# A change to a kernel

A Trainium2 kernel in raw Bass. Each change is traced through the code before it is run; then its result is given, and at the end why.

## The inputs

From the reference program:

~~~python
kernel_name = 'mk_pixart_seq_d4_seqx_r8_1edab1'
~~~

The reference program's inputs, by name, type and shape:

~~~text
x: float32 [16, 128, 128]
cond_1024: float32 [16, 128]
ctx_1024: float32 [16, 77, 128]
mask_BxS2_bf1: bool [16, 77]
mask_SxS_bk0: bool [128, 128]
L0_xcond_adaLN_W: float32 [128, 1152]
L0_xcond_adaLN_b: float32 [1152]
L0_xcond_norm1_w: float32 [128]
L0_xcond_qkv_W: float32 [128, 384]
L0_xcond_attn_out_W: float32 [128, 128]
L0_xcond_normc_w: float32 [128]
L0_xcond_cq_W: float32 [128, 128]
L0_xcond_ck_W: float32 [128, 128]
L0_xcond_cv_W: float32 [128, 128]
L0_xcond_co_W: float32 [128, 128]
L0_xcond_norm2_w: float32 [128]
L0_xcond_mlp_W1: float32 [128, 512]
L0_xcond_mlp_b1: float32 [512]
L0_xcond_mlp_W2: float32 [512, 128]
L0_xcond_mlp_b2: float32 [128]
L1_xcond_Wq: float32 [128, 128]
L1_xcond_bq: float32 [128]
L1_xcond_Wkv: float32 [128, 256]
L1_xcond_bkv: float32 [256]
L1_xcond_Wp: float32 [128, 128]
L1_xcond_bp: float32 [128]
L1_xcond_Wss_q: float32 [128, 256]
L1_xcond_bss_q: float32 [256]
L1_xcond_Wss_kv: float32 [128, 256]
L1_xcond_bss_kv: float32 [256]
L2_xcond_ada_w: float32 [128, 768]
L2_xcond_ada_b: float32 [768]
L2_xcond_qkv_w: float32 [128, 384]
L2_xcond_qkv_b: float32 [384]
L2_xcond_self_o_w: float32 [128, 128]
L2_xcond_self_o_b: float32 [128]
L2_xcond_norm2_g: float32 [128]
L2_xcond_norm2_b: float32 [128]
L2_xcond_q_w: float32 [128, 128]
L2_xcond_q_b: float32 [128]
L2_xcond_kv_w: float32 [128, 256]
L2_xcond_kv_b: float32 [256]
L2_xcond_cross_o_w: float32 [128, 128]
L2_xcond_cross_o_b: float32 [128]
L2_xcond_mlp_w1: float32 [128, 512]
L2_xcond_mlp_b1: float32 [512]
L2_xcond_mlp_w2: float32 [512, 128]
L2_xcond_mlp_b2: float32 [128]
L3_xcond_ln_gamma: float32 [128]
L3_xcond_ln_beta: float32 [128]
L3_xcond_Wq: float32 [128, 128]
L3_xcond_Wk: float32 [128, 128]
L3_xcond_Wv: float32 [128, 128]
L3_xcond_router_W: float32 [384, 3]
L3_xcond_router_b: float32 [3]
L3_xcond_e_w1: float32 [3, 384, 256]
L3_xcond_e_b1: float32 [3, 256]
L3_xcond_e_w2: float32 [3, 256, 128]
L3_xcond_e_b2: float32 [3, 128]
L3_xcond_gate_w1: float32 [384, 128]
L3_xcond_gate_b1: float32 [128]
L3_xcond_gate_w2: float32 [128, 128]
L3_xcond_gate_b2: float32 [128]
L3_xcond_out_w: float32 [128, 128]
L3_xcond_out_b: float32 [128]
~~~

## The kernel

This version passes the check below. Parts that the changes do not touch are left out, as marked.

~~~python
from contextlib import ExitStack
import numpy as np
import concourse.bass as bass
from concourse import mybir
F32 = mybir.dt.float32
BF16 = mybir.dt.bfloat16
U8 = mybir.dt.uint8
ACT = mybir.ActivationFunctionType
ALU = mybir.AluOpType
AX = mybir.AxisListType.X
B, T, D, C = 16, 128, 128, 77
H, HD = 16, 8
GB = 4
NS = 2
ITERS = B // (GB * NS)
N = GB * T
# ... lines 17 to 50 stand in the diff
       dict(kw=C, q="wq1", k="wkv1", v=None, bq="bq1", bk="bk1", o="wp1", row=R_P1, gate=None),
       dict(kw=T, q="qkv2", k=1, v=2, bq="qb2", bk="kb2", o="so2", row=R_S2, gate=3),
       dict(kw=C, q="q2", k="kv2", v=None, bq="cq2", bk="ck2", o="co2", row=R_C2, gate=None)]
KBLK = [W_AT["qkv0"] + 1, W_AT["ck0"], W_AT["wkv1"], W_AT["qkv2"] + 1, W_AT["kv2"]]
VBLK = [W_AT["qkv0"] + 2, W_AT["cv0"], W_AT["wkv1"] + 1, W_AT["qkv2"] + 2, W_AT["kv2"] + 1]
def norm_parts(k):
    return [(f"l{k}", "stat"), (f"l{k}", "apply"), (f"l{k}", "t")]
X3_PARTS = ["q", "k", "v", "s", "pt", "ev", "lg", "lt"] + [f"h{c}" for c in range(7)] + ["e0", "e1", "e2", "rt", "g", "y"]
BETWEEN = [
# ... lines 60 to 68 left out
JOBS = NAT * NS * GB
def merge(k, s_att, between, s_bet, first, last):
    out, done = [], 0
    for i in range(4 * GB):
        out.append(("A", (k * NS + s_att) * GB + i // 4, i % 4))
        upto = len(between) * (i - first + 1) // (last - first + 1) if first <= i <= last else (
            len(between) if i > last else 0)
        while done < upto:
# ... lines 77 to 87 stand in the diff
        for _job in ([_u[1] + "a", _u[1] + "b"] if _u in (("p0", "q"), ("p0", "k")) else [_u[1]]):
            LIN_AT[(_u[0], _s, _job)] = _n
            _n += 1
LIN_JOBS = _n
assert LIN_JOBS % 2 == 0
# ... lines 93 to 97 left out
GATED = ["o0", "o1", "m0", "o3", "m1", "x3"]
GATED_ORDER = [(u[0], s) for kind, u, s in UNITS if kind == "B" and u[1] == "y" and u[0] in GATED]
def norm_turn(it, k, s):
    return it * len(LN_ORDER) + LN_ORDER.index((k, s)) + 1
def gated_turn(it, st, s):
    return it * len(GATED_ORDER) + GATED_ORDER.index((st, s)) + 1
def job_turn(it, j, part=0, per=1):
    return it * (JOBS * per) + j * per + part + 1
def job_of(j):
# ... lines 107 to 113 stand in the diff
        def sb(name, shape, dt=F32):
            return ctx.enter_context(nc.sbuf_tensor(name, shape, dt))
        def ps(name, shape, dt=F32):
            return ctx.enter_context(nc.psum_tensor(name, shape, dt))
        def sem(name):
            return ctx.enter_context(nc.semaphore(name))
        lin = ps("lin", [128, 2, 512])
        sco = ps("sco", [128, 2, 512])
        sct = ps("sct", [128, 2, 512])
        avp = ps("avp", [128, 512])
        mtp = ps("mtp", [128, 1024], BF16)
        W = sb("W", [128, NW, 128])
        Wrot = sb("Wrot", [128, 2, 128])
        col = sb("col", [128, NCOL])
        rw = sb("rw", [128, 3, 3])
        rb = sb("rb", [3, 1])
        condT = sb("condT", [128, B])
        scondT = sb("scondT", [128, B])
        modv = sb("modv", [128, 21, B])
        tab = sb("tab", [128, NT, B])
        cosT = sb("cosT", [128, T])
        sinT = sb("sinT", [128, T])
        ident = sb("ident", [128, 128])
        identb = sb("identb", [128, 128], BF16)
        rowb = sb("rowb", [128, NR, 128], BF16)
        oneb = sb("oneb", [128, 512], BF16)
        ind48 = sb("ind48", [128, H])
        indb = sb("indb", [128, H, 128], BF16)
        onesp = sb("onesp", [128, 4, 32])
        mqk8 = sb("mqk8", [128, T], U8)
        mkq8 = sb("mkq8", [128, T], U8)
        mc8 = sb("mc8", [1, B * C], U8)
        mqk = sb("mqk", [128, T], BF16)
# ... lines 147 to 155 stand in the diff
            gbc.append(sb(f"gbc{s}", [128, GB, NG * 128]))
            tabg.append(sb(f"tabg{s}", [128, NT, GB]))
            mcg.append(sb(f"mcg{s}", [128, GB, C], BF16))
            mv.append(sb(f"mv{s}", [128, GB, 2]))
            bst.append(sb(f"bst{s}", [128, GB, 6]))
            rstd.append(sb(f"rstd{s}", [128, 2, GB]))
            xn.append(sb(f"xn{s}", [128, GB, D]))
            hT.append(sb(f"hT{s}", [128, N]))
            qT.append(sb(f"qT{s}", [128, N]))
            qb.append(sb(f"qb{s}", [128, N], BF16))
            kT.append(sb(f"kT{s}", [128, N]))
            Vp.append(sb(f"Vp{s}", [128, GB, H, 32]))
# ... lines 168 to 192 stand in the diff
        silu_done = sem("silu_done")
# ... lines 194 to 200 stand in the diff
        lin_free = [sem(f"lin_free{i}") for i in range(2)]
        ln_bn, ln_stats, ln_eps, ln_rstd, ln_xn = (sem(n) for n in ("ln_bn", "ln_stats", "ln_eps", "ln_rstd", "ln_xn"))
        rope_parts, rope_q, rope_k, qb_ready = (sem(n) for n in ("rope_parts", "rope_q", "rope_k", "qb_ready"))
        kbd_ready, kbb_ready = sem("kbd_ready"), sem("kbb_ready")
        s_full, s_free, m_ready, mhi_ready, m_split, mt_full, mt_ready = (sem(n) for n in (
            "s_full", "s_free", "m_ready", "mhi_ready", "m_split", "mt_full", "mt_ready"))
        st_full, st_free, av_full, rden_ready, av_free = (sem(n) for n in (
            "st_full", "st_free", "av_full", "rden_ready", "av_free"))
# ... lines 209 to 215 stand in the diff
            return W[:, a, :] if n == 1 else W[:, a:a + n, :]
        def c_(name, k=0):
            a = C_AT[name] + k
            return col[:, a:a + 1]
        def hold(eng):
            eng.nop(nofuse=True)
        def lin_ready(eng, it, st, s, job):
            eng.wait_ge(lin_full[lin_bank(st, s, job)], lin_turn(it, st, s, job))
        def lin_taken(eng, it, st, s, job):
            eng.wait_ge(lin_free[lin_bank(st, s, job)], lin_turn(it, st, s, job) + 1)
            hold(eng)
        def lin_ap(st, s, job, p=128):
            return lin[0:p, lin_bank(st, s, job), :]
        def diag(s, kw):
            v = Vp[s][0:kw]
            return bass.AP(tensor=v.tensor, offset=v.offset, ap=[list(v.ap[0]), [128, 16], [40, 4], [1, 8]])
        def res_ready(eng, it, st, s):
            before = {"l0": None, "l1": "o0", "l2": "o1", "l3": "m0", "l5": "o2", "l6": "o3", "l7": "o4", "l8": "m1"}[st]
            if before in GATED:
                eng.wait_ge(x_ready, gated_turn(it, before, s))
            elif before:
                lin_taken(eng, it, before, s, "y")
# ... lines 238 to 263 stand in the diff
                    base = it * (NS * GB) + s * GB
# ... lines 265 to 277 stand in the diff
                t = C if k == 4 else 128
                eps = 1e-6 if k in (5, 6, 7) else 1e-5
                pool.wait_ge(ln_stats, norm_turn(it, k, s))
                hold(pool)
                nc.gpsimd.tensor_scalar(rstd[s][0:t, 0, :], mv[s][0:t, :, 1], eps, None, ALU.add).then_inc(ln_eps, 1)
# ... lines 283 to 285 left out
            def keys(it, j, half):
# ... lines 287 to 296 left out
                nc.gpsimd.tensor_tensor(kbd[:, j % 3, h0:h0 + 8, 0:kw], k.broadcast_to([128, 8, kw]),
                                        hm[:, h0:h0 + 8].broadcast_to([128, 8, kw]), ALU.mult).then_inc(kbd_ready, 1)
            with pool.Fori(0, ITERS) as it:
                for kind, u, s in UNITS:
# ... lines 301 to 304 left out
                    elif kind == "A" and s in (0, 2) and u + 2 < JOBS:
                        keys(it, u + 2, s // 2)
                    elif kind == "B" and u[1] == "stat":
# ... lines 308 to 315 stand in the diff
                nc.scalar.activation(dst, src, ACT.Identity, **kw).then_inc(lin_free[lin_bank(st, s, job)], 1)
            def norm(it, k, s):
                st, t = f"l{k}", (C if k == 4 else 128)
                lin_ready(act, it, st, s, "t")
                src = lin_ap(st, s, "t")
                dst = hid[s][:, 5, :] if k == 4 else hT[s][:]
                for b in range(GB):
                    i = nc.scalar.activation(dst[:, b * t:(b + 1) * t], src[:, b * t:(b + 1) * t], ACT.Identity,
                                             bias=tabg[s][:, 2 * k + 1, b:b + 1], scale=tabg[s][:, 2 * k, b:b + 1])
                i.then_inc(lin_free[lin_bank(st, s, "t")], 1)
            def project(it, a, s, part):
                A, st = ATT[a], f"p{a}"
                if a > 0 and part != "v":
                    dst, n, bias = (qT, N, A["bq"]) if part == "q" else (kT, GB * A["kw"], A["bk"])
# ... lines 330 to 342 left out
            def mlp(it, k, s, c):
                st = f"m{k}"
                lin_ready(act, it, st, s, f"h{c}")
                nc.scalar.activation(hid[s][:, c, :], lin_ap(st, s, f"h{c}"), ACT.Gelu_apprx_tanh,
                                     bias=c_("m10" if k == 0 else "m12", c)).then_inc(
                                         lin_free[lin_bank(st, s, f"h{c}")], 1)
            def mixture(it, s, part):
# ... lines 350 to 352 left out
                elif part == "s":
# ... lines 354 to 358 left out
                    i.then_inc(lin_free[lin_bank(st, s, "s")], 1)
# ... lines 360 to 366 left out
                elif part[0] == "h":
                    c = int(part[1:])
                    lin_ready(act, it, st, s, part)
                    for b in range(GB):
                        i = nc.scalar.activation(hid[s][:, c, b * T:(b + 1) * T],
                                                 lin_ap(st, s, part)[:, b * T:(b + 1) * T],
                                                 ACT.Silu, bias=tabg[s][:, T_ANCHOR + c, b:b + 1])
                    i.then_inc(lin_free[lin_bank(st, s, part)], 1)
                elif part == "rt":
                    copy_out(it, st, s, "rt", oT[s][:], lin_ap(st, s, "rt"))
                elif part == "g":
                    lin_ready(act, it, st, s, "g")
                    nc.scalar.activation(hid[s][:, 5, :], lin_ap(st, s, "g"), ACT.Sigmoid).then_inc(
                        lin_free[lin_bank(st, s, "g")], 1)
            with act.Fori(0, ITERS) as it:
                for kind, u, s in UNITS:
                    if kind == "START":
                        for j, half in ((0, 0), (0, 1), (1, 0)):
                            narrow(it, j, half)
                    elif kind == "A":
                        if s == 0 and u + 1 < JOBS:
                            narrow(it, u + 1, 1)
                        exps(it, u, s)
                        if s == 3 and u + 2 < JOBS:
                            narrow(it, u + 2, 0)
                    elif kind == "B":
# ... lines 393 to 405 left out
        def _(dve):
            v = nc.vector
            n_setup = [0]
            def chain(i):
                n_setup[0] += 1
                i.then_inc(setup_dve, 1)
                dve.wait_ge(setup_dve, n_setup[0])
            v.memset(rowb[:], 0.0).then_inc(lin_free[0], 1)
            for s in range(NS):
                v.memset(mcg[s][:], 0.0)
            v.memset(rden[:], 0.0).then_inc(lin_free[1], 1)
            v.memset(oneb[:], 1.0).then_inc(s_free, 2)
# ... lines 418 to 436 stand in the diff
                    for r, nm in enumerate(("g2", "b2") if k == 6 else ("gam", "bet")):
                        v.tensor_copy(tab[:, 2 * k + r, :], c_(nm).broadcast_to([128, B]))
                    continue
                shift, scale, wcol = site
                w = c_(wcol) if wcol else 1.0
                v.tensor_scalar(tab[:, 2 * k, :], modv[:, scale, :], 1.0, w, ALU.add, ALU.mult)
# ... lines 443 to 469 stand in the diff
                if k != 4:
                    res_ready(dve, it, f"l{k}", s)
                for b in range(GB):
                    i = v.bn_stats(bst[s][0:t, b, :], src[0:t, b, :])
                i.then_inc(ln_bn, 1)
                dve.wait_ge(ln_bn, norm_turn(it, k, s))
                hold(dve)
                for b in range(GB):
                    i = v.bn_aggr(mv[s][0:t, b, :], bst[s][0:t, b, :])
# ... lines 479 to 485 stand in the diff
                    i = v.tensor_scalar((ctxs if k == 4 else xn)[s][0:t, b, :], src[0:t, b, :], mv[s][0:t, b, 0:1],
                                        rstd[s][0:t, 1, b:b + 1], ALU.subtract, ALU.mult)
                i.then_inc(ln_xn, 1)
            def values(it, a, s):
                st, kw = f"p{a}", ATT[a]["kw"]
                lin_ready(dve, it, st, s, "v")
                v.tensor_copy(diag(s, kw), lin_ap(st, s, "v", kw).rearrange(
                    "p (c h d) -> p c h d", h=4, d=8)).then_inc(lin_free[lin_bank(st, s, "v")], 1)
            def project(it, a, s, part):
# ... lines 495 to 498 left out
                if a == 0:
                    r, dst, done = (0, qT, rope_q) if part == "q" else (1, kT, rope_k)
                    for u, (job, tbl) in enumerate(((part + "a", cosT), (part + "b", sinT))):
                        lin_ready(dve, it, st, s, job)
                        v.tensor_tensor(t1[s][:, 2 * r + u, :].rearrange("p (b t) -> p b t", b=GB),
                                        lin_ap(st, s, job).rearrange("p (b t) -> p b t", b=GB),
                                        tbl[:].unsqueeze(1).broadcast_to([128, GB, T]), ALU.mult).then_inc(
# ... lines 506 to 508 left out
                    v.tensor_tensor(dst[s][:], t1[s][:, 2 * r, :], t1[s][:, 2 * r + 1, :], ALU.add).then_inc(done, 1)
                if part == "q":
# ... lines 511 to 514 left out
                    v.tensor_copy(qb[s][:], qT[s][:]).then_inc(qb_ready, 1)
# ... lines 516 to 521 left out
            def split(it, j):
# ... lines 523 to 525 left out
                v.tensor_tensor(mhl[:, 32:48], mx[:], mhl[:, 0:16], ALU.subtract).then_inc(m_split, 1)
# ... lines 527 to 529 left out
            def normalise(it, j):
                _, s, b = job_of(j)
                n = job_turn(it, j)
                dve.wait_ge(av_full, n)
                v.reciprocal(rden[:], avp[:, T:2 * T]).then_inc(rden_ready, 1)
                dve.wait_ge(rden_ready, n)
                v.tensor_tensor(oT[s][:, b * T:(b + 1) * T], avp[:, 0:T], rden[:], ALU.mult).then_inc(av_free, 1)
            def add_result(it, st, s, gate):
                lin_ready(dve, it, st, s, "y")
                y = lin_ap(st, s, "y").rearrange("p (b d) -> p b d", b=GB)
                free = lin_free[lin_bank(st, s, "y")]
                if gate is None:
                    v.tensor_tensor(xs[s][:], xs[s][:], y, ALU.add).then_inc(free, 1)
# ... lines 543 to 550 stand in the diff
                if part == "q":
                    lin_ready(dve, it, st, s, "q")
                    v.tensor_copy(qT[s][:], lin_ap(st, s, "q")).then_inc(lin_free[lin_bank(st, s, "q")], 1)
                elif part == "v":
                    lin_ready(dve, it, st, s, "v")
                    v.tensor_copy(hid[s][0:C, 6, :], lin_ap(st, s, "v", C)).then_inc(lin_free[lin_bank(st, s, "v")], 1)
                elif part == "s":
                    lin_ready(dve, it, st, s, "s")
# ... lines 559 to 561 left out
                    v.tensor_scalar(mx3[s][:, 1, :], mx3[s][:, 0, :], -float(D) ** -0.5, None,
                                    ALU.mult).then_inc(x3_neg, 1)
                elif part == "pt":
                    lin_taken(dve, it, st, s, "s")
                    v.tensor_reduce(mx3[s][:, 2, :], xn[s][:, :, 0:C], AX, ALU.add).then_inc(x3_sum, 1)
# ... lines 567 to 569 left out
                    v.tensor_tensor(xn[s][:, :, 0:C], xn[s][:, :, 0:C],
                                    mx3[s][:, 3, :].unsqueeze(2).broadcast_to([128, GB, C]), ALU.mult).then_inc(x3_p, 1)
                    lin_ready(dve, it, st, s, "pt")
                    v.tensor_copy(oT[s][0:C, :], lin_ap(st, s, "pt", C)).then_inc(lin_free[lin_bank(st, s, "pt")], 1)
                elif part == "lt":
# ... lines 575 to 578 left out
                    v.tensor_tensor(pr3[s][:, 0], lt, mx3[s][:, 0, :].unsqueeze(2).broadcast_to([128, GB, 3]),
                                    ALU.subtract).then_inc(lin_free[lin_bank(st, s, "lt")], 1)
                elif part == "h2":
                    dve.wait_ge(r3_exp, one)
                    v.tensor_reduce(mx3[s][:, 1, :], pr3[s][:, 1], AX, ALU.add).then_inc(r3_sum, 1)
                    dve.wait_ge(r3_sum, one)
                    v.reciprocal(mx3[s][:, 2, :], mx3[s][:, 1, :]).then_inc(r3_rec, 1)
                    dve.wait_ge(r3_rec, one)
                    v.tensor_tensor(pr3[s][:, 2], pr3[s][:, 1], mx3[s][:, 2, :].unsqueeze(2).broadcast_to([128, GB, 3]),
# ... lines 588 to 598 stand in the diff
                        if e == 0:
                            i = v.tensor_scalar(xn[s][:, b, :], src[:, b * D:(b + 1) * D], p, None, ALU.mult)
                        else:
                            i = v.scalar_tensor_tensor(out=xn[s][:, b, :], in0=src[:, b * D:(b + 1) * D], scalar=p,
                                                       in1=xn[s][:, b, :], op0=ALU.mult, op1=ALU.add)
                    i.then_inc(lin_free[lin_bank(st, s, part)], 1)
                elif part == "y":
                    lin_taken(dve, it, st, s, "g")
                    add_result(it, st, s, hid[s][:, 5, :].rearrange("p (b d) -> p b d", b=GB))
            with dve.Fori(0, ITERS) as it:
                for kind, u, s in UNITS:
# ... lines 610 to 625 left out
                    elif kind == "B":
# ... lines 627 to 634 left out
                        elif st[0] in "om" and part == "y":
                            if st == "o0":
                                dve.wait_ge(g_in_s[s], it * 16 + 16)
                            g = gate_of.get(st)
                            add_result(it, st, s, None if g is None else gbc[s][:, :, g * 128:(g + 1) * 128])
                        elif st == "x3":
                            mixture(it, s, part)
# ... lines 642 to 662 stand in the diff
                i.then_inc(lin_full[lin_bank(st, s, job)], 1)
            def linear(it, st, s, job, parts, n, m=128):
                take(it, st, s, job)
                for c, (w, a) in enumerate(parts):
                    i = mm(lin_ap(st, s, job, m)[:, 0:n], w, a, start=(c == 0), stop=(c == len(parts) - 1))
                give(st, s, job, i)
            def tokens(it, st, s, job, src, wts, bias=None, t=T):
# ... lines 670 to 709 left out
            def scores(it, j, g):
                a, s, b = job_of(j)
                kw = ATT[a]["kw"]
                if b == 0 and g == 0:
                    pe.wait_ge(qb_ready, nth(it, a, s, NAT))
# ... lines 715 to 763 left out
            def outproj(it, a, s):
                pe.wait_ge(av_free, job_turn(it, (a * NS + s) * GB + GB - 1) + 1)
                tokens(it, f"o{a}", s, "y", [oT[s][:]], [wblk(ATT[a]["o"])], ATT[a]["row"])
            def mlp(it, k, s, part):
                st = f"m{k}"
                w1, w2 = ("m10", "m20") if k == 0 else ("m12", "m22")
# ... lines 770 to 778 left out
            def mixture(it, s, part):
# ... lines 780 to 814 left out
                elif part == "lt":
                    lin_taken(pe, it, st, s, "lg")
                    take(it, st, s, "lt")
                    hold(pe)
                    for b in range(GB):
                        i = nc.tensor.transpose(lin_ap(st, s, "lt")[:, 3 * b:3 * b + 3], lgT[s][:, b * T:(b + 1) * T],
                                                ident[0:3, 0:3])
                    give(st, s, "lt", i)
# ... lines 823 to 829 stand in the diff
                    for r in range(2):
                        lin_taken(pe, it, st, s, f"h{2 * e + r}")
# ... lines 832 to 839 stand in the diff
                elif part == "g":
                    lin_taken(pe, it, st, s, "h6")
                    tokens(it, st, s, "g", [hid[s][:, 6, :]], [wblk("g2")], R_GATE)
                elif part == "y":
                    lin_taken(pe, it, st, s, "rt")
                    tokens(it, st, s, "y", [oT[s][:]], [wblk("ow3")], R_OUT)
# ... lines 846 to 851 stand in the diff
                    elif kind == "A":
                        if s == 3 and u + 1 < JOBS:
# ... lines 854 to 864 left out
                    elif kind == "END":
                        av(it, JOBS - 1, 0)
                        av(it, JOBS - 1, 1)
# ... lines 868 to 875 stand in the diff
                            project(it, k, s, part)
                        elif st[0] == "o":
# ... lines 878 to 882 left out
def shape_constants():
# ... lines 884 to 891 left out
    onesp = np.zeros((128, 4, 32), np.float32)
# ... lines 893 to 895 left out
    return np.ascontiguousarray(cos), np.ascontiguousarray(sin), np.eye(128, dtype=np.float32), ind, onesp, hmask
def kernel(**inputs):
# ... lines 898 to 900 left out
    cos, sin, ident, ind, onesp, hmask = shape_constants()
    def blocks(w):
        r, c = w.shape[0] // 128, w.shape[1] // 128
        return w.reshape(r, 128, c, 128).transpose(1, 0, 2, 3).reshape(128, r * c, 128)
    e1, e2 = a["L3_xcond_e_w1"], a["L3_xcond_e_w2"]
    parts = {"ada0": a["L0_xcond_adaLN_W"], "qkv0": a["L0_xcond_qkv_W"], "ao0": a["L0_xcond_attn_out_W"],
             "cq0": a["L0_xcond_cq_W"], "ck0": a["L0_xcond_ck_W"], "cv0": a["L0_xcond_cv_W"],
             "co0": a["L0_xcond_co_W"], "m10": a["L0_xcond_mlp_W1"], "m20": a["L0_xcond_mlp_W2"],
             "wq1": a["L1_xcond_Wq"], "wkv1": a["L1_xcond_Wkv"], "wp1": a["L1_xcond_Wp"],
             "ssq": a["L1_xcond_Wss_q"], "sskv": a["L1_xcond_Wss_kv"], "ada2": a["L2_xcond_ada_w"],
# ... lines 911 to 927 stand in the diff
    modb = np.concatenate([b0[[0, 1, 3, 4, 6, 7]], a["L1_xcond_bss_q"].reshape(2, 128),
                           a["L1_xcond_bss_kv"].reshape(2, 128), b2[[0, 1, 3, 4]],
                           a["L3_xcond_e_b1"].reshape(6, 128), a["L3_xcond_gate_b1"].reshape(1, 128)])
    cparts = {"modb": modb, "n1": a["L0_xcond_norm1_w"], "nc": a["L0_xcond_normc_w"], "n2": a["L0_xcond_norm2_w"],
              "g2": a["L2_xcond_norm2_g"], "b2": a["L2_xcond_norm2_b"], "gam": a["L3_xcond_ln_gamma"],
              "bet": a["L3_xcond_ln_beta"], "bq1": a["L1_xcond_bq"], "bk1": a["L1_xcond_bkv"][:128],
              "bv1": a["L1_xcond_bkv"][128:], "qb2": a["L2_xcond_qkv_b"][:128], "kb2": a["L2_xcond_qkv_b"][128:256],
              "vb2": a["L2_xcond_qkv_b"][256:], "cq2": a["L2_xcond_q_b"], "ck2": a["L2_xcond_kv_b"][:128],
              "cv2": a["L2_xcond_kv_b"][128:], "m10": a["L0_xcond_mlp_b1"], "m12": a["L2_xcond_mlp_b1"]}
# ... lines 937 to 943 stand in the diff
    rb = np.ascontiguousarray(a["L3_xcond_router_b"].reshape(3, 1))
    m2, mc = a["mask_SxS_bk0"], a["mask_BxS2_bf1"]
# ... lines 946 to 952 stand in the diff
    nc = bacc.Bacc("TRN2", target_bir_lowering=False, num_devices=1)
    ins, args = {}, []
    for name, arr in arrays:
        ins[f"in_{name}"] = arr
        dt = U8 if arr.dtype == bool else mybir.dt.from_np(arr.dtype)
        args.append(nc.dram_tensor(f"in_{name}", arr.shape, dt, kind="ExternalInput").ap())
    out = nc.dram_tensor("out", (T, B, D), F32, kind="ExternalOutput").ap()
    build(nc, *args, out)
    r = run_bass_kernel_spmd(nc, [ins], core_ids=[0])
    return np.ascontiguousarray(r.results[0]["out"].transpose(1, 0, 2))
~~~

## The check

Each version is built for the chip and then run in the instruction-level simulator with its race detector on. The run must end, and the outputs must be finite and agree with the reference within bounds. A version can fail by a data race, a semaphore race, a deadlock, NaN or inf, wrong values, a read of memory that it has not written, or a refusal by the build. The simulator fills memory that was never written with NaN and refuses most reads of bytes that still belong to an earlier tile.

## Change 1, to the kernel above

~~~diff
--- before.py
+++ after.py
@@ -17,34 +17,36 @@
 NC = GB * C
 HALF = T // 2
 BIG = 2.0 ** 100
-W_PARTS = [("ada0", 9), ("ssq", 2), ("sskv", 2), ("ada2", 6), ("qkv0", 3), ("ao0", 1), ("cq0", 1), ("ck0", 1), ("cv0", 1), ("co0", 1), ("m10", 4),
-           ("m20", 4), ("wq1", 1), ("wkv1", 2), ("wp1", 1), ("qkv2", 3),
-           ("so2", 1), ("q2", 1), ("kv2", 2), ("co2", 1), ("m12", 4), ("m22", 4), ("q3", 1), ("k3", 1),
-           ("v3", 1), ("e1", 18), ("e2", 6), ("g1", 3), ("g2", 1), ("ow3", 1)]
-W_AT, _n = {}, 0
-for _name, _k in W_PARTS:
-    W_AT[_name] = _n
-    _n += _k
-NW = _n
+S_PARTS = [("ada0", 9), ("ssq", 2), ("sskv", 2), ("ada2", 6), ("e1a", 6), ("g1a", 1)]
+W_PARTS = [("qkv0", 3), ("wp1", 1), ("so2", 1), ("co2", 1), ("ck0", 1), ("cv0", 1), ("ao0", 1), ("cq0", 1),
+           ("co0", 1), ("wkv1", 2), ("m10", 4), ("m20", 4), ("wq1", 1), ("qkv2", 3), ("q2", 1), ("kv2", 2),
+           ("m12", 4), ("m22", 4), ("q3", 1), ("k3", 1), ("v3", 1), ("e1", 12), ("e2", 6), ("g1", 2), ("g2", 1),
+           ("ow3", 1)]
+NW_FIRST = 8
+def block_table(parts):
+    at, n = {}, 0
+    for name, k in parts:
+        at[name] = n
+        n += k
+    return at, n
+S_AT, NSW = block_table(S_PARTS)
+W_AT, NW = block_table(W_PARTS)
 C_PARTS = [("modb", 21), ("n1", 1), ("nc", 1), ("n2", 1), ("g2", 1), ("b2", 1), ("gam", 1), ("bet", 1),
            ("bq1", 1), ("bk1", 1), ("bv1", 1), ("qb2", 1), ("kb2", 1), ("vb2", 1), ("cq2", 1), ("ck2", 1),
            ("cv2", 1), ("m10", 4), ("m12", 4), ("hmask", 16)]
-C_AT, _n = {}, 0
-for _name, _k in C_PARTS:
-    C_AT[_name] = _n
-    _n += _k
-NCOL = _n
+C_AT, NCOL = block_table(C_PARTS)
 T_ANCHOR, T_COND, NT = 18, 25, 26
-MODS = ([(W_AT["ada0"] + c, 0) for c in (0, 1, 3, 4, 6, 7)] + [(W_AT["ssq"] + c, 1) for c in (0, 1)]
-        + [(W_AT["sskv"] + c, 1) for c in (0, 1)] + [(W_AT["ada2"] + c, 1) for c in (0, 1, 3, 4)]
-        + [(W_AT["e1"] + 6 * e + 4 + r, 0) for e in range(3) for r in range(2)] + [(W_AT["g1"] + 2, 0)])
+MODS = ([(S_AT["ada0"] + c, 0) for c in (0, 1, 3, 4, 6, 7)] + [(S_AT["ssq"] + c, 1) for c in (0, 1)]
+        + [(S_AT["sskv"] + c, 1) for c in (0, 1)] + [(S_AT["ada2"] + c, 1) for c in (0, 1, 3, 4)]
+        + [(S_AT["e1a"] + c, 0) for c in range(6)] + [(S_AT["g1a"], 0)])
 NORMS = [(0, 1, "n1"), (2, 3, "nc"), (4, 5, "n2"), (7, 6, None), (9, 8, None), (10, 11, None), None,
          (12, 13, None), None]
-GATES = [(W_AT["ada0"] + 2, 0), (W_AT["ada0"] + 5, 0), (W_AT["ada0"] + 8, 0), (W_AT["ada2"] + 2, 1),
-         (W_AT["ada2"] + 5, 1)]
+GATES = [(S_AT["ada0"] + 2, 0), (S_AT["ada0"] + 5, 0), (S_AT["ada0"] + 8, 0), (S_AT["ada2"] + 2, 1),
+         (S_AT["ada2"] + 5, 1)]
 NG = len(GATES)
 R_M0, R_P1, R_S2, R_C2, R_M2, R_OUT, R_GATE, R_E = 0, 1, 2, 3, 4, 5, 6, 7
 NR = 10
+FOLDED = [(R_P1, "bv1", "wp1"), (R_S2, "vb2", "so2"), (R_C2, "cv2", "co2")]
 NLN, NAT = 9, 5
 ATT = [dict(kw=T, q="qkv0", k=1, v=2, bq=None, bk=None, o="ao0", row=None, gate=0),
        dict(kw=C, q="cq0", k="ck0", v="cv0", bq=None, bk=None, o="co0", row=None, gate=1),
@@ -77,11 +79,24 @@
             out.append(("B", between[done], s_bet))
             done += 1
     return out
+def weave(a, b):
+    out, done = [], 0
+    for i, u in enumerate(b):
+        while done < len(a) * (i + 1) // len(b):
+            out.append(a[done])
+            done += 1
+        out.append(u)
+    return out
 UNITS = [("B", u, 0) for u in BETWEEN[0]] + [("START", None, None)]
+F0, F1, L1, F2, L2, F3, L3 = 2, 3, 10, 3, 10, 3, 15
+LATE = 28
 for _k in range(NAT):
-    UNITS += merge(_k, 0, BETWEEN[_k], 1, 0 if _k == 0 else 3, 10)
-    UNITS += merge(_k, 1, BETWEEN[_k + 1], 0, 3, 10 if _k + 1 < NAT else 15)
-UNITS += [("END", None, None)] + [("B", u, 1) for u in BETWEEN[NAT]]
+    UNITS += merge(_k, 0, BETWEEN[_k], 1, F0 if _k == 0 else F1, L1)
+    if _k + 1 < NAT:
+        UNITS += merge(_k, 1, BETWEEN[_k + 1], 0, F2, L2)
+    else:
+        UNITS += merge(_k, 1, BETWEEN[NAT][:-LATE], 0, F3, L3)
+UNITS += [("END", None, None)] + weave([("B", u, 0) for u in BETWEEN[NAT][-LATE:]], [("B", u, 1) for u in BETWEEN[NAT]])
 LIN_AT, _n = {}, 0
 for _kind, _u, _s in UNITS:
     if _kind == "B" and _u[1] not in ("stat", "apply"):
@@ -107,7 +122,7 @@
     return j // (NS * GB), j // GB % NS, j % GB
 def nth(it, k, s, kinds, b=0, per=1):
     return it * (kinds * NS * per) + (k * NS + s) * per + b + 1
-def build(nc, x_in, ctx_in, ctxT_in, condT_in, w_in, col_in, row_in, rw_in, rb_in, gb_in, mqk_in, mkq_in,
+def build(nc, x_in, ctx_in, ctxT_in, condT_in, ws_in, w_in, col_in, vcol_in, row_in, rw_in, rb_in, gb_in, mqk_in, mkq_in,
           mc_in, cos_in, sin_in, ident_in, ind_in, onesp_in, out):
     ctx = ExitStack()
     with ctx:
@@ -147,9 +162,10 @@
         mkq = sb("mkq", [128, T], BF16)
         mcb = sb("mcb", [1, B * C], BF16)
         mhalf = sb("mhalf", [128, GB])
-        xs, ctxs, ctxT, gbc, tabg, mcg = [], [], [], [], [], []
+        xin, xs, ctxs, ctxT, gbc, tabg, mcg = [], [], [], [], [], [], []
         mv, bst, rstd, xn, hT, qT, qb, kT, t1, Vp, oT, hid = [], [], [], [], [], [], [], [], [], [], [], []
         for s in range(NS):
+            xin.append(sb(f"xin{s}", [128, GB, D]))
             xs.append(sb(f"x{s}", [128, GB, D]))
             ctxs.append(sb(f"ctx{s}", [C, GB, D]))
             ctxT.append(sb(f"ctxT{s}", [128, GB, C]))
@@ -168,25 +184,26 @@
             oT.append(sb(f"oT{s}", [128, N]))
             hid.append(sb(f"hid{s}", [128, 7, N]))
             t1.append(hid[s][:, 0:4, :])
-        row = hid[0][0:1].rearrange("p c n -> p (c n)")[:, 0:NR * 128].rearrange("p (r d) -> p r d", r=NR)
-        rowr = hid[1][0:1].rearrange("p c n -> p (c n)")[:, 0:2 * NR * 128].rearrange("p (t r d) -> p t r d", t=2, r=NR)
+        WS = hid[1][:].rearrange("p c n -> p (c n)")[:, 0:NSW * 128].rearrange("p (k d) -> p k d", d=128)
+        row, row_left, row_left2 = (hid[0][0:NR, 4, i * D:(i + 1) * D] for i in range(3))
+        row_part = qb[0][0:NR, 0:3 * D].rearrange("p (i d) -> p i d", i=3)
+        vcol = hid[0][:, 5, 0:3 * NR].rearrange("p (c r) -> p c r", r=NR)
         mx3 = [sb(f"mx3{s}", [128, 4, GB]) for s in range(NS)]
         pr3 = [sb(f"pr3{s}", [128, 3, GB, 3]) for s in range(NS)]
         lgT = [sb(f"lgT{s}", [3, N]) for s in range(NS)]
         kbd = sb("kbd", [128, 3, H, 128])
         kbb = sb("kbb", [128, 2, H, 128], BF16)
-        rows3 = kbb[0:1].rearrange("p i h k -> p (i h k)")[:, 0:2 * NR * 128].rearrange("p (t r d) -> p t r d", t=2, r=NR)
-        P1 = sb("P1", [128, H, T])
-        P = [W[:, 0:H, :], P1[:]]
-        gbrow, grow = (P1[0:B, i * NG:(i + 1) * NG, :].rearrange("p g d -> p (g d)") for i in range(2))
+        P = [sb(f"P{i}", [128, H, T]) for i in range(2)]
+        gbrow, grow = (P[1][0:B, i * NG:(i + 1) * NG, :].rearrange("p g d -> p (g d)") for i in range(2))
         mx = sb("mx", [128, H])
         mhl = sb("mhl", [128, 128], BF16)
         mT = sb("mT", [128, T], BF16)
         rden = sb("rden", [128, T])
         gdram = nc.dram_tensor("gate_rows", (B, NG * 128), F32, kind="Internal").ap()
-        loaded = sem("loaded")
+        cond_in, consts_in, w_first_in, w_rest_in = (sem(n) for n in ("cond_in", "consts_in", "w_first_in", "w_rest_in"))
         gate_rows_out = sem("gate_rows_out")
         x_in_s = [sem(f"x_loaded{s}") for s in range(NS)]
+        ctx_in_s = [sem(f"ctx_loaded{s}") for s in range(NS)]
         g_in_s = [sem(f"gates_loaded{s}") for s in range(NS)]
         stored = [sem(f"stored{s}") for s in range(NS)]
         zeroed = sem("zeroed")
@@ -194,7 +211,7 @@
         mods_done, modv_done, tab_done = sem("mods_done"), sem("modv_done"), sem("tab_done")
         gates_mm, grow_done = sem("gates_mm"), sem("grow_done")
         setup_dve = sem("setup_dve")
-        rows_in = sem("rows_in")
+        rows_done, rows_in = sem("rows_done"), sem("rows_in")
         bias_mm = sem("bias_mm")
         group_tab = sem("group_tab")
         lin_full = [sem(f"lin_full{i}") for i in range(2)]
@@ -209,7 +226,7 @@
         x_ready = sem("x_ready")
         x3_max, x3_neg, x3_sum, x3_rec, x3_p = (sem(n) for n in ("x3_max", "x3_neg", "x3_sum", "x3_rec", "x3_p"))
         r3_max, r3_exp, r3_sum, r3_rec, r3_p = (sem(n) for n in ("r3_max", "r3_exp", "r3_sum", "r3_rec", "r3_p"))
-        NCONST = 18
+        NCOND, NCONST, NREST = 4, 13, 3
         gate_of = {"o0": 0, "o1": 1, "m0": 2, "o3": 3, "m1": 4}
         def wblk(name, k=0, n=1):
             a = W_AT[name] + k
@@ -238,26 +255,32 @@
         block = ctx.enter_context(nc.Block())
         @block.sync
         def _(sp):
-            for dst, src in ((condT, condT_in), (ident, ident_in), (col, col_in), (row, row_in), (rw, rw_in),
-                             (rb, rb_in), (gbrow, gb_in), (cosT, cos_in), (sinT, sin_in), (ind48, ind_in),
-                             (onesp, onesp_in), (mqk8, mqk_in), (mkq8, mkq_in), (mc8, mc_in)):
-                sp.dma_start(dst if dst is gbrow or dst is row else dst[:], src).then_inc(loaded, 16)
-            for i in range(4):
-                a, b = NW * i // 4, NW * (i + 1) // 4
-                sp.dma_start(W[:, a:b, :], w_in[:, a:b, :]).then_inc(loaded, 16)
-            sp.wait_ge(tab_done, 1)
-            sp.dma_start(rowb[1:3], rows3).then_inc(rows_in, 16)
-            sp.wait_ge(grow_done, 1)
-            sp.dma_start(gdram, grow).then_inc(gate_rows_out, 16)
-            sp.wait_ge(gate_rows_out, 16)
-            with sp.Fori(0, ITERS) as it:
+            for dst, src in ((condT[:], condT_in), (col[:], col_in), (WS[:, 0:13, :], ws_in[:, 0:13, :]),
+                             (WS[:, 13:NSW, :], ws_in[:, 13:NSW, :])):
+                sp.dma_start(dst, src).then_inc(cond_in, 16)
+            sp.dma_start(xin[0][:], x_in[:, 0:GB, :]).then_inc(x_in_s[0], 16)
+            for dst, src in ((ident[:], ident_in), (mqk8[:], mqk_in), (mkq8[:], mkq_in), (mc8[:], mc_in),
+                             (ind48[:], ind_in), (row, row_in), (vcol, vcol_in), (gbrow, gb_in), (cosT[:], cos_in),
+                             (sinT[:], sin_in), (onesp[:], onesp_in), (rw[:], rw_in), (rb[:], rb_in)):
+                sp.dma_start(dst, src).then_inc(consts_in, 16)
+            for s in range(1, NS):
+                sp.dma_start(xin[s][:], x_in[:, s * GB:(s + 1) * GB, :]).then_inc(x_in_s[s], 16)
+            def groups(it, more):
                 for s in range(NS):
                     base = it * (NS * GB) + s * GB
-                    sp.dma_start(xs[s][:], x_in[:, bass.ds(base, GB), :]).then_inc(x_in_s[s], 16)
-                    sp.dma_start(ctxs[s][:], ctx_in[:, bass.ds(base, GB), :]).then_inc(x_in_s[s], 16)
-                    sp.dma_start(ctxT[s][:], ctxT_in[:, bass.ds(base, GB), :]).then_inc(x_in_s[s], 16)
+                    sp.dma_start(ctxs[s][:], ctx_in[:, bass.ds(base, GB), :]).then_inc(ctx_in_s[s], 16)
+                    sp.dma_start(ctxT[s][:], ctxT_in[:, bass.ds(base, GB), :]).then_inc(ctx_in_s[s], 16)
+                sp.wait_ge(gate_rows_out, 16)
+                for s in range(NS):
+                    base = it * (NS * GB) + s * GB
                     gsrc = gdram[bass.ds(base, GB), :]
                     sp.dma_start(gbc[s][:], gsrc.partition_broadcast(128)).then_inc(g_in_s[s], 16)
+                if more:
+                    for s in range(NS):
+                        sp.wait_ge(x_ready, gated_turn(it, "o0", s))
+                        hold(sp)
+                        base = (it + 1) * (NS * GB) + s * GB
+                        sp.dma_start(xin[s][:], x_in[:, bass.ds(base, GB), :]).then_inc(x_in_s[s], 16)
                 for s in range(NS):
                     sp.wait_ge(x_ready, gated_turn(it, "x3", s))
                     hold(sp)
@@ -265,13 +288,17 @@
                     sp.dma_start(out[:, bass.ds(base, GB), :], xs[s][:]).then_inc(stored[s], 16)
                 for s in range(NS):
                     sp.wait_ge(stored[s], it * 16 + 16)
-                    hold(sp)
+                    if more:
+                        hold(sp)
+            with sp.Fori(0, ITERS - 1) as it:
+                groups(it, True)
+            groups(ITERS - 1, False)
         @block.gpsimd
         def _(pool):
             nc.gpsimd.memset(mhalf[:], -0.5).then_inc(zeroed, 1)
             for s in range(NS):
                 nc.gpsimd.memset(Vp[s][:], 0.0).then_inc(zeroed, 1)
-            pool.wait_ge(loaded, 16 * NCONST)
+            pool.wait_ge(cond_in, 16 * NCOND)
             pool.wait_ge(zeroed, 1 + NS)
             hm = col[:, C_AT["hmask"]:C_AT["hmask"] + H].unsqueeze(2)
             def norm(it, k, s):
@@ -308,8 +335,18 @@
                         norm(it, int(u[0][1:]), s)
         @block.scalar
         def _(act):
-            act.wait_ge(loaded, 16 * NCONST)
+            act.wait_ge(cond_in, 16 * NCOND)
             nc.scalar.activation(scondT[:], condT[:], ACT.Silu).then_inc(silu_done, 1)
+            act.dma_start(W[:, 0:NW_FIRST, :], w_in[:, 0:NW_FIRST, :]).then_inc(w_first_in, 16)
+            for i in range(NREST):
+                a, b = (NW_FIRST + (NW - NW_FIRST) * k // NREST for k in (i, i + 1))
+                act.dma_start(W[:, a:b, :], w_in[:, a:b, :]).then_inc(w_rest_in, 16)
+            act.wait_ge(grow_done, 1)
+            act.dma_start(gdram, grow).then_inc(gate_rows_out, 16)
+            act.wait_ge(rows_done, 1)
+            for i in range(3):
+                act.dma_start(rowb[i:i + 1], row_part[:, i, :]).then_inc(rows_in, 16)
+            act.wait_ge(consts_in, 16 * NCONST)
             def copy_out(it, st, s, job, dst, src, bias=None):
                 lin_ready(act, it, st, s, job)
                 kw = {} if bias is None else {"bias": bias}
@@ -418,19 +455,13 @@
             v.memset(mhl[:], 0.0).then_inc(st_free, 2)
             chain(v.memset(mx[:], 0.0))
             v.memset(mT[:], 0.0).then_inc(av_free, 1)
-            dve.wait_ge(loaded, 16 * NCONST)
+            dve.wait_ge(consts_in, 16 * NCONST)
             v.tensor_copy(identb[:], ident[:])
             v.tensor_copy(indb[:], ind48[:].unsqueeze(2).broadcast_to([128, H, 128]))
             for dst, src in ((mqk, mqk8), (mkq, mkq8), (mcb, mc8)):
                 v.tensor_scalar(dst[:], src[:], -1.0, BIG, ALU.add, ALU.mult)
-            for i in range(2):
-                wv = wblk("qkv0", i).rearrange("p (h t j) -> p h t j", t=2, j=4)
-                rv = Wrot[:, i, :].rearrange("p (h t j) -> p h t j", t=2, j=4)
-                v.tensor_scalar(rv[:, :, 0, :], wv[:, :, 1, :], -1.0, None, ALU.mult)
-                i_ = v.tensor_copy(rv[:, :, 1, :], wv[:, :, 0, :])
-            chain(i_)
             dve.wait_ge(mods_done, 1)
-            chain(v.tensor_tensor(modv[:], lin[:, 0, 0:21 * B].rearrange("p (c b) -> p c b", b=B),
+            chain(v.tensor_tensor(modv[:], sct[:, 0, 0:21 * B].rearrange("p (c b) -> p c b", b=B),
                                   col[:, 0:21].unsqueeze(2).broadcast_to([128, 21, B]), ALU.add))
             for k, site in enumerate(NORMS):
                 if site is None:
@@ -443,27 +474,36 @@
                 v.tensor_copy(tab[:, 2 * k + 1, :], modv[:, shift, :])
             v.tensor_copy(tab[:, T_ANCHOR:T_ANCHOR + 7, :], modv[:, 14:21, :])
             chain(v.tensor_copy(tab[:, T_COND, :], condT[:]))
+            dve.wait_ge(w_first_in, 16)
+            for i in range(2):
+                wv = wblk("qkv0", i).rearrange("p (h t j) -> p h t j", t=2, j=4)
+                rv = Wrot[:, i, :].rearrange("p (h t j) -> p h t j", t=2, j=4)
+                v.tensor_scalar(rv[:, :, 0, :], wv[:, :, 1, :], -1.0, None, ALU.mult)
+                i_ = v.tensor_copy(rv[:, :, 1, :], wv[:, :, 0, :])
+            i_.then_inc(tab_done, 1)
             dve.wait_ge(gates_mm, 1)
             for i in range(NG):
                 i_ = v.tensor_tensor(grow[:, i * 128:(i + 1) * 128],
-                                     (lin[0:B, 1, i * 128:(i + 1) * 128] if i < 4 else avp[0:B, 0:128]),
+                                     (sct[0:B, 1, i * 128:(i + 1) * 128] if i < 4 else avp[0:B, 0:128]),
                                      gbrow[:, i * 128:(i + 1) * 128], ALU.add)
             i_.then_inc(grow_done, 1)
             dve.wait_ge(bias_mm, 1)
-            for i, r in enumerate((R_P1, R_S2, R_C2)):
-                i_ = v.tensor_tensor(row[:, r, :], sco[0:1, 0, i * 128:(i + 1) * 128], row[:, r, :], ALU.add)
-            chain(i_)
-            chain(v.tensor_copy(rowb[0:1], row))
-            chain(v.tensor_tensor(rowr[:, 0], row, rowb[0:1], ALU.subtract))
-            chain(v.tensor_copy(rows3[:, 0], rowr[:, 0]))
-            chain(v.tensor_tensor(rowr[:, 1], rowr[:, 0], rows3[:, 0], ALU.subtract))
-            v.tensor_copy(rows3[:, 1], rowr[:, 1]).then_inc(tab_done, 1)
+            chain(v.tensor_tensor(row, sco[0:NR, 0, 0:128], row, ALU.add))
+            chain(v.tensor_copy(row_part[:, 0, :], row))
+            chain(v.tensor_tensor(row_left, row, row_part[:, 0, :], ALU.subtract))
+            chain(v.tensor_copy(row_part[:, 1, :], row_left))
+            chain(v.tensor_tensor(row_left2, row_left, row_part[:, 1, :], ALU.subtract))
+            v.tensor_copy(row_part[:, 2, :], row_left2).then_inc(rows_done, 1)
             def statistics(it, k, s):
                 t = C if k == 4 else 128
-                src = ctxs[s] if k == 4 else xs[s]
+                src = {0: xin, 4: ctxs}.get(k, xs)[s]
+                if k == 4:
+                    dve.wait_ge(ctx_in_s[s], it * 32 + 32)
+                    hold(dve)
                 if k == 0:
                     base = it * (NS * GB) + s * GB
-                    dve.wait_ge(x_in_s[s], it * 48 + 48)
+                    dve.wait_ge(x_in_s[s], it * 16 + 16)
+                    hold(dve)
                     v.tensor_copy(tabg[s][:], tab[:, :, bass.ds(base, GB)])
                     v.tensor_copy(mcg[s][0:1].rearrange("p b c -> p (b c)"),
                                   mcb[:, bass.ds(base * C, GB * C)]).then_inc(group_tab, 1)
@@ -479,7 +519,7 @@
                 i.then_inc(ln_stats, 1)
             def apply(it, k, s):
                 t = C if k == 4 else 128
-                src = ctxs[s] if k == 4 else xs[s]
+                src = {0: xin, 4: ctxs}.get(k, xs)[s]
                 dve.wait_ge(ln_stats, norm_turn(it, k, s))
                 dve.wait_ge(ln_rstd, norm_turn(it, k, s))
                 for b in range(GB):
@@ -543,8 +583,8 @@
                 else:
                     v.tensor_tensor(t1[s][:, 0, :].rearrange("p (b d) -> p b d", b=GB), y, gate, ALU.mult).then_inc(free, 1)
                     lin_taken(dve, it, st, s, "y")
-                    v.tensor_tensor(xs[s][:], xs[s][:], t1[s][:, 0, :].rearrange("p (b d) -> p b d", b=GB),
-                                    ALU.add).then_inc(x_ready, 1)
+                    v.tensor_tensor(xs[s][:], (xin if st == "o0" else xs)[s][:],
+                                    t1[s][:, 0, :].rearrange("p (b d) -> p b d", b=GB), ALU.add).then_inc(x_ready, 1)
             def mixture(it, s, part):
                 st = "x3"
                 one = nth(it, 0, s, 1)
@@ -588,11 +628,11 @@
                                     ALU.mult).then_inc(r3_p, 1)
                 elif part[0] == "e" and part != "ev":
                     e = int(part[1:])
-                    lin_ready(dve, it, st, s, part)
                     if e == 0:
                         dve.wait_ge(r3_p, one)
                     else:
                         lin_taken(dve, it, st, s, f"e{e - 1}")
+                    lin_ready(dve, it, st, s, part)
                     src = lin_ap(st, s, part)
                     for b in range(GB):
                         p = pr3[s][:, 2, b, e:e + 1]
@@ -642,21 +682,21 @@
         @block.tensor
         def _(pe):
             mm = nc.tensor.matmul
-            pe.wait_ge(loaded, 16 * NCONST)
+            pe.wait_ge(cond_in, 16 * NCOND)
             pe.wait_ge(silu_done, 1)
-            pe.wait_ge(lin_free[0], 1)
-            pe.wait_ge(lin_free[1], 1)
             for c, (blk, silu) in enumerate(MODS):
-                i = mm(lin[:, 0, c * B:(c + 1) * B], W[:, blk, :], (scondT if silu else condT)[:], start=True, stop=True)
+                i = mm(sct[:, 0, c * B:(c + 1) * B], WS[:, blk, :], (scondT if silu else condT)[:], start=True, stop=True)
             i.then_inc(mods_done, 1)
             for c, (blk, silu) in enumerate(GATES):
-                dst = lin[0:B, 1, c * 128:(c + 1) * 128] if c < 4 else avp[0:B, 0:128]
-                i = mm(dst, (scondT if silu else condT)[:], W[:, blk, :], start=True, stop=True)
+                dst = sct[0:B, 1, c * 128:(c + 1) * 128] if c < 4 else avp[0:B, 0:128]
+                i = mm(dst, (scondT if silu else condT)[:], WS[:, blk, :], start=True, stop=True)
             i.then_inc(gates_mm, 1)
-            for c, (cn, wn) in enumerate((("bv1", "wp1"), ("vb2", "so2"), ("cv2", "co2"))):
-                i = mm(sco[0:1, 0, c * 128:(c + 1) * 128], c_(cn), wblk(wn), start=True, stop=True)
+            pe.wait_ge(consts_in, 16 * NCONST)
+            pe.wait_ge(w_first_in, 16)
+            for c, (_, _, wn) in enumerate(FOLDED):
+                i = mm(sco[0:NR, 0, 0:128], vcol[:, c, :], wblk(wn), start=(c == 0), stop=(c == len(FOLDED) - 1))
             i.then_inc(bias_mm, 1)
-            pe.wait_ge(rows_in, 16)
+            pe.wait_ge(tab_done, 1)
             def take(it, st, s, job):
                 pe.wait_ge(lin_free[lin_bank(st, s, job)], lin_turn(it, st, s, job))
             def give(st, s, job, i):
@@ -823,7 +863,7 @@
                 elif part[0] == "h":
                     c = int(part[1:])
                     e, r = c // 2, c % 2
-                    w0, w1 = (wblk("e1", 6 * e + r), wblk("e1", 6 * e + 2 + r)) if c < 6 else (wblk("g1", 0), wblk("g1", 1))
+                    w0, w1 = (wblk("e1", 4 * e + r), wblk("e1", 4 * e + 2 + r)) if c < 6 else (wblk("g1", 0), wblk("g1", 1))
                     linear(it, st, s, part, [(w0, h), (w1, ev)], N)
                 elif part[0] == "e":
                     e = int(part[1:])
@@ -832,8 +872,8 @@
                     tokens(it, st, s, part, [hid[s][:, 2 * e + r, :] for r in range(2)],
                            [wblk("e2", 2 * e + r) for r in range(2)], R_E + e)
                 elif part == "rt":
+                    lin_taken(pe, it, st, s, "e2")
                     take(it, st, s, "rt")
-                    lin_taken(pe, it, st, s, "e2")
                     for b in range(GB):
                         i = nc.tensor.transpose(lin_ap(st, s, "rt")[:, b * T:(b + 1) * T], xn[s][:, b, :], ident[:])
                     give(st, s, "rt", i)
@@ -846,6 +886,8 @@
             with pe.Fori(0, ITERS) as it:
                 for kind, u, s in UNITS:
                     if kind == "START":
+                        pe.wait_ge(rows_done, 1)
+                        pe.wait_ge(rows_in, 48)
                         for g in range(4):
                             scores(it, 0, g)
                         turn(it, 0)
@@ -868,8 +910,12 @@
                     elif kind == "B":
                         st, part = u
                         k = int(st[1:])
-                        if u == ("l0", "t") or u == ("p1", "k"):
+                        if u == ("p1", "k"):
                             pe.wait_ge(group_tab, nth(it, 0, s, 1))
+                            pe.wait_ge(ctx_in_s[s], it * 32 + 32)
+                            hold(pe)
+                            if s == 1:
+                                pe.wait_ge(w_rest_in, 16 * NREST)
                         if part == "t":
                             norm(it, k, s)
                         elif st[0] == "p":
@@ -911,17 +957,14 @@
              "qkv2": a["L2_xcond_qkv_w"], "so2": a["L2_xcond_self_o_w"], "q2": a["L2_xcond_q_w"],
              "kv2": a["L2_xcond_kv_w"], "co2": a["L2_xcond_cross_o_w"], "m12": a["L2_xcond_mlp_w1"],
              "m22": a["L2_xcond_mlp_w2"], "q3": a["L3_xcond_Wq"], "k3": a["L3_xcond_Wk"], "v3": a["L3_xcond_Wv"],
-             "g1": a["L3_xcond_gate_w1"], "g2": a["L3_xcond_gate_w2"], "ow3": a["L3_xcond_out_w"]}
-    wl = []
-    for name, n in W_PARTS:
-        if name == "e1":
-            wl += [blocks(e1[e]) for e in range(3)]
-        elif name == "e2":
-            wl += [blocks(e2[e]) for e in range(3)]
-        else:
-            wl.append(blocks(parts[name]))
-            assert wl[-1].shape[1] == n
-    w = np.ascontiguousarray(np.concatenate(wl, axis=1))
+             "g2": a["L3_xcond_gate_w2"], "ow3": a["L3_xcond_out_w"]}
+    parts = {name: blocks(v) for name, v in parts.items()}
+    parts.update(e1=np.concatenate([blocks(e1[e][:256]) for e in range(3)], axis=1),
+                 e1a=np.concatenate([blocks(e1[e][256:]) for e in range(3)], axis=1),
+                 g1=blocks(a["L3_xcond_gate_w1"][:256]), g1a=blocks(a["L3_xcond_gate_w1"][256:]),
+                 e2=np.concatenate([blocks(e2[e]) for e in range(3)], axis=1))
+    assert all(parts[name].shape[1] == n for name, n in S_PARTS + W_PARTS)
+    ws, w = (np.ascontiguousarray(np.concatenate([parts[name] for name, _ in p], axis=1)) for p in (S_PARTS, W_PARTS))
     def cols(v):
         return v.reshape(-1, 128).T
     b0, b2 = a["L0_xcond_adaLN_b"].reshape(9, 128), a["L2_xcond_ada_b"].reshape(6, 128)
@@ -937,7 +980,10 @@
     col = np.ascontiguousarray(np.concatenate([hmask if n == "hmask" else cols(cparts[n]) for n, _ in C_PARTS], axis=1))
     row = np.ascontiguousarray(np.stack([a["L0_xcond_mlp_b2"], a["L1_xcond_bp"], a["L2_xcond_self_o_b"],
                                          a["L2_xcond_cross_o_b"], a["L2_xcond_mlp_b2"], a["L3_xcond_out_b"],
-                                         a["L3_xcond_gate_b2"], *a["L3_xcond_e_b2"]])[None])
+                                         a["L3_xcond_gate_b2"], *a["L3_xcond_e_b2"]]))
+    vcol = np.zeros((128, len(FOLDED), NR), np.float32)
+    for c, (r, name, _) in enumerate(FOLDED):
+        vcol[:, c, r] = cparts[name]
     gb = np.concatenate([b0[2], b0[5], b0[8], b2[2], b2[5]])
     gb = np.ascontiguousarray(np.broadcast_to(gb[None], (B, NG * 128)))
     rw = np.ascontiguousarray(a["L3_xcond_router_W"].reshape(3, 128, 3).transpose(1, 0, 2))
@@ -946,7 +992,7 @@
     arrays = [("x", np.ascontiguousarray(a["x"].transpose(1, 0, 2))),
               ("ctx", np.ascontiguousarray(a["ctx_1024"].transpose(1, 0, 2))),
               ("ctxT", np.ascontiguousarray(a["ctx_1024"].transpose(2, 0, 1))),
-              ("condT", np.ascontiguousarray(a["cond_1024"].T)), ("w", w), ("col", col), ("row", row), ("rw", rw),
+              ("condT", np.ascontiguousarray(a["cond_1024"].T)), ("ws", ws), ("w", w), ("col", col), ("vcol", vcol), ("row", row), ("rw", rw),
               ("rb", rb), ("gb", gb), ("mqk", np.ascontiguousarray(m2)), ("mkq", np.ascontiguousarray(m2.T)),
               ("mc", np.ascontiguousarray(mc.reshape(1, B * C))), ("cos", cos), ("sin", sin),
               ("ident", ident), ("ind", ind), ("onesp", onesp)]
~~~

### Trace

1. Hunks in order.
- Tables: weights split into `S_PARTS` (WS) and `W_PARTS` (W); `MODS` and `GATES` index `S_AT`; `FOLDED` added.
- `weave`, `LATE`: new unit order at the end.
- `build` arguments gain `ws_in` and `vcol_in`.
- Buffers: `xin` added; WS over `hid[1]`; `row`, `row_left`, `row_left2` and `vcol` over `hid[0]`; `row_part` over `qb[0]`; both `P` own memory.
- Semaphores: `loaded` becomes `cond_in`, `consts_in`, `w_first_in`, `w_rest_in`; `ctx_in_s` and `rows_done` added.
- SP: new load order, x prefetch, last trip peeled.
- Pool waits `cond_in`.
- ACT issues weight, gate-row and bias-row DMAs.
- DVE setup: Wrot moved, results read from `sct`, rows split over NR partitions.
- Statistics, apply and o0 read `xin`.
- Mixture e/rt: wait order swapped.
- PE: setup banks change, `rows_in` moves to START, p1 k waits ctx and `w_rest_in`.
- Host arrays follow.

2. Tables and sizes. NSW = 9+2+2+6+6+1 = 26, so WS needs 3328 floats of the 3584 in `hid[1]`. NW falls from 87 to 61, saving 26 x 512 = 13312 bytes per partition. `xin` adds 4096 and the second `P` adds 4096, so the total shrinks. The e1 index `4 * e + r` and `4 * e + 2 + r` matches 12 blocks of `e1[e][:256]`; `e1a` holds 2 per expert, in the order `MODS` reads. Values close.

3. Counts. `cond_in` has 4 DMAs (condT, col, two WS) and NCOND = 4. `consts_in` has 13 and NCONST = 13. `w_rest_in` has 3 and NREST = 3; `w_first_in` is 16. The first eight W blocks are qkv0 (3), wp1, so2, co2, ck0, cv0, which cover Wrot, p0 and `FOLDED`.

4. Is W beyond block 7 read before `pe.wait_ge(w_rest_in, 16 * NREST)`, which sits at p1 k with s == 1? ao0 is first used at o0 for s=0, in `merge(0, 1, BETWEEN[1], 0, ...)`, after `merge(0, 0, BETWEEN[0], 1, ...)`. If p1 k is in `BETWEEN[0]`, the wait is earlier. The contents of `BETWEEN` are left out, and no failure is shown.

5. Setup PSUM. MODS write `sct` bank 0 (336 columns), GATES `sct` bank 1 and `avp`. DVE reads bank 0 after `mods_done`, bank 1 and `avp` after `gates_mm`. PE may write bank 1 while DVE reads bank 0, but these are different banks. The bias group writes `sco[0:NR, 0, 0:128]`, read after `bias_mm`. Attention reuses these banks only from START on, after `pe.wait_ge(rows_done, 1)`, and `rows_done` is DVE's last setup increment. Closed. The three folded matmuls accumulate with `start=(c == 0)`; each `vcol[:, c, :]` has one nonzero column, so rows 1, 2, 3 receive their products. Values close.

6. WS over `hid[1]`: the first DVE overwrite is `t1[1]` at p0 for s=1, after `dve.wait_ge(gates_mm, 1)`, when every PE read of WS is done. `hid[0]` slots 4 and 5 are read by PE before `bias_mm` and by DVE in its own setup; ACT's first write of slot 5 follows work that PE issues later. Closed.

7. Operands. The row split runs on partitions 0 to 9 from start 0, bf16 outputs in `qb[0]`, columns 0 to 383. Each dependent step is held by `chain`. The DMA `rowb[i:i+1] <- row_part[:, i, :]` moves 10 x 128 bf16 on each side, without a cast, as HWDGE requires. `rowb` was zeroed by DVE before `rows_done`. Legal.

8. x path. `xin[s]` is loaded once before the loop (16) and once per non-final trip. Trip 0 waits 16, trip 1 waits 32. The reload waits `x_ready` at o0, after DVE's last read of `xin` in add_result. The o0 write to `xs` in trip 1 must follow trip 0's store: DVE waits `g_in_s[s]` at 32 there, and SP issues that load only after `sp.wait_ge(stored[s], it * 16 + 16)`. ITERS = 2, so the peeled trip has it = 1. Closed.

9. `group_tab` dropped at l0 t: ACT reads `tabg` after lin_full, which follows PE's transpose of `xn`; DVE writes `xn` after the `tabg` copy and after two semaphore waits on later DVE work. Closed.

10. Now `row_part` in `qb[0]`. Its reader is ACT's queue: `act.wait_ge(rows_done, 1)` then three `act.dma_start(rowb[i:i+1], row_part[:, i, :]).then_inc(rows_in, 16)`. The reads end only when `rows_in` reaches 48. The next writer of these bytes is `v.tensor_copy(qb[s][:], qT[s][:]).then_inc(qb_ready, 1)` at p0 q, s=0, trip 0, which covers all 512 columns on 128 partitions. Is that write behind `rows_in`?

11. The only printed wait on it is PE's `pe.wait_ge(rows_in, 48)`, at START. UNITS begins with `BETWEEN[0]` for s=0, and START comes after. PE's l0 t and p0 q jobs therefore run before that wait; the old wait `rows_in` ahead of all units is removed and replaced by `tab_done`, which DVE gives before the row split.

12. Could another chain carry the order? DVE's p0 q needs ln_xn, PE's transpose, ACT's hT copy, PE's qa and qb products and its own rope. ACT reaches the hT copy after issuing the three DMAs, but it never waits `rows_in`. Issue is not completion: the Trainium skill's DMA page says that only the full semaphore increment tells that data has landed, and names a fixed cost of about 2 µs.

13. Could the left-out lines 511 to 514 hold the order through PE? After START's wait, PE's first act is `scores(it, 0, 0)`, which begins with `pe.wait_ge(qb_ready, ...)`. Nothing PE increments after `rows_in` can come before `qb_ready`, so a DVE wait on such an increment would be a deadlock. ACT and Pool show no wait on `rows_in`. Only a direct DVE wait on it could help; those lines are untouched by the change, and the old code had no need of one, since PE's wait stood first.

14. So the DMA's read of `qb[0][0:10, 0:384]` and DVE's write of the same bytes are unordered. The data may often be read in time, but the race detector judges order.

15. Remaining places. In e0 to e2 and rt only the order of two waits changes, and both are met by earlier units. In `weave`, s=0 keeps ahead: for part x of L, 28(x+1)/L exceeds x-(L-28) for every x < L, so the `one` counters still rise s=0 then s=1. All engines but SP walk the same UNITS. No deadlock appears.

16. Forecast: the build passes and values are sound, but the bias-row DMAs out of `qb[0]` are not ordered with DVE's first `qb[0]` write, because the wait on `rows_in` stands at START, after p0 q. The remaining doubt is the left-out lines before that write. A data race is expected first.

Verdict before the run: it fails with a data race (chance of passing: 20 in 100).

### Result

The version failed with a data race.

~~~text
RaceCondition: Single-core race (core 0)
WRITE(qb0) without proper synchronization with prior op READ(qb0) that updates rows_in to 16, but this WRITE only waited on rows_in >= 0. The prior op is SDMA packets on HWDGE queue of Activation (qActDynamicHW) engines 0,1,2,3,4,5,6,7,8,9 (#5 on engine 0).
Prior Instruction I-667 : ACT DMACopy wait:S[rows_done]>=1 out=[dt.bfloat16@rowb_set:[[1280, 1], [128, 10], [1, 128]]] in=[dt.bfloat16@qb0_set:[[512, 10], [1, 1], [1, 128]]] queue=qActDynamicHW mode=Copy oob_is_err=True cce_op=AluOpType.bypass single_packet=False ant_dge_precooked=False  update:S[rows_in]+=16
Current Instruction I-2154 : DVE TensorCopy wait:S[rope_q]>=R[DVE_tmp_2151] out=[dt.bfloat16@qb0_set:[[512, 128], [1, 512]]] in=[dt.float32@qT0_set:[[512, 128], [1, 512]]]  update:S[qb_ready]++1
~~~

## Trying a fix

Steps 10 to 14 found it: I-2154 overwrites `qb0` under `rope_q` alone, while I-667's read is retired only by `rows_in`. DVE must itself wait for 48. Same slip: `grow` in `P[1]`, whose read only `gate_rows_out` retires; ACT, likely its next writer, must wait too.

~~~diff
--- before.py
+++ after.py
@@ -419,4 +419,5 @@
                 for kind, u, s in UNITS:
                     if kind == "START":
+                        act.wait_ge(gate_rows_out, 16)
                         for j, half in ((0, 0), (0, 1), (1, 0)):
                             narrow(it, j, half)
@@ -553,4 +554,5 @@
                     else:
                         lin_taken(dve, it, st, s, "q")
+                    dve.wait_ge(rows_in, 48)
                     v.tensor_copy(qb[s][:], qT[s][:]).then_inc(qb_ready, 1)
             def maxima(it, j, g):
~~~

The three bias-row DMAs add exactly 48, and the gate-row DMA adds 16. ACT issues all four before its loop and none needs a later DVE or ACT step, so the waits cannot deadlock. Both stay satisfied in trip 1. No memory or value changes. The remaining risk is another overlay or a left-out line whose order rested on the old setup waits. Chance of passing: 82 in 100.

The patched version passed the check.

The pass confirms that `dve.wait_ge(rows_in, 48)` cures the reported race, though the patched version was not run on a chip. DVE's first `qb` copy now waits for the bias-row DMAs. The try's "DVE must itself wait for 48" is too strict: any chain that puts the copy behind the full count would do, for example an ACT wait for 48 before its first unit, since by step 12 DVE's rope needs ACT's hT copy. The `gate_rows_out` hunk was not tested alone and rests on a guess that left-out ACT lines write `P[1]` next, so it may add more order than needed.

## Why change 1 failed

The deciding rule is the message's ordering check, and the Trainium skill's DMA page backs it: only the full semaphore count tells that a DMA is done. In the first kernel the DMA read its rows from `kbb`, not `qb`, and PE's `rows_in` wait came before every unit.

On a chip. There is no ordering here either, so bias rows could be corrupted; how often is not run.

The trace in hindsight. The forecast was right. Steps 10 to 14 decided it, and the patched version's pass confirms that a direct DVE wait on `rows_in` suffices.

Step 2 is false: "the second `P` adds 4096". H x T x 4 = 16 x 128 x 4 = 8192 bytes; with 4096 for `xin`, growth is 12288 against 13312 saved, so the total still shrinks, by 1024.

Steps 4 and 13 lean on left-out lines; the result settles step 13's doubt, as the message counts no DVE wait on `rows_in` before the write. Step 15 passes over `act.dma_start(gdram, grow)`, which reads `P[1]`; later `P` writers are left out, so a race there is likely at most, and no run showed one. The patched version's wait on `gate_rows_out` puts that read ahead of ACT's work from START on. Step 15 also says that both swapped waits are met by earlier units; in e0 to e2, `lin_ready` is met by PE's product of the same unit, and no deadlock follows from it.

To carry over. When a setup buffer is aliased onto a working buffer and read by a DMA, find the first later writer of those bytes and check that it is ordered behind the DMA's completion semaphore, especially if the change moves that semaphore's wait later.
